# A change to a kernel

A Trainium2 kernel in raw Bass. Each change is traced through the code before it is run; then its result is given, and at the end why.

## The inputs

From the reference program:

~~~python
kernel_name = 'mk_sandwich_d1_jaxref_r8_d1a82f'
~~~

The reference program's inputs, by name, type and shape:

~~~text
L0_attn_x: float32 [8, 512, 128]
L0_attn_Wq: float32 [128, 128]
L0_attn_Wk1: float32 [128, 128]
L0_attn_Wk2: float32 [128, 128]
L0_attn_Wv: float32 [128, 128]
L0_attn_Wo: float32 [128, 128]
L0_attn_lambda_logit: float32 [16]
L0_ffn_gate_w: float32 [8, 128]
L0_ffn_w1: float32 [8, 128, 352]
L0_ffn_w2: float32 [8, 352, 128]
L0_ffn_w3: float32 [8, 128, 352]
L0_ffn_sw1: float32 [128, 192]
L0_ffn_sw2: float32 [192, 128]
L0_ffn_sw3: float32 [128, 192]
~~~

## The kernel

This version passes the check below. Parts that the changes do not touch are left out, as marked.

~~~python
import concourse.bass as bass
from concourse import mybir
from contextlib import ExitStack
def diff_attention_moe_layer(nc, x, Wq, Wk1, Wk2, Wv, Wo, lam, gate_w, w1, w2, w3, sw1, sw2, sw3, out):
    fp32, bf16 = mybir.dt.float32, mybir.dt.bfloat16
    ALU, ACT, AX = mybir.AluOpType, mybir.ActivationFunctionType, mybir.AxisListType
    B, T, D = x.shape
    P = 128
    H = lam.shape[0]
    HD = D // H
    NJ = T // P
    G = 4
    NG = H // G
    STEPS = NJ * NG
    SLOTS = STEPS * G
    E, _, HID = w1.shape
    SH = sw1.shape[1]
    SCALE = float(HD) ** -0.5
    EPS = 1e-5
# ... lines 20 to 50 stand in the diff
        def sb(name, shape, dt=fp32):
            return ctx.enter_context(nc.sbuf_tensor(name, shape, dt))
        def bank(name):
            return ctx.enter_context(nc.psum_tensor(name, [P, 512], fp32))
        def sem(name):
            return ctx.enter_context(nc.semaphore(name))
        stacks = [sb(n, [KR, H, T], bf16) for n in ("q_stack", "k1_stack", "k2_stack")]
        ex = sb("ex", [P, 2, 2, G, T])
# ... lines 59 to 68 stand in the diff
        xin, n1T, xres = sb("xin", [P, NJ, D]), sb("n1T", [P, T]), sb("xres", [P, NJ, D])
        qf = sb("qf", [P, 3, T])
        parts = sb("parts", [P, 3, PARTS, T], bf16)
        osb = sb("osb", [P, NG, P])
        on = sb("on", [P, H, HD])
        ao, n2, onT = (osb[:, i, :] for i in range(3))
        wT = sb("wT", [P, 5, P])
        gT = sb("gT", [P, E])
        ident = sb("ident", [P, P])
        identb, maskb = sb("identb", [P, P], bf16), sb("maskb", [P, P], bf16)
        maskf = sb("maskf", [P, P])
        nlam = sb("nlam", [P, H])
# ... lines 81 to 87 stand in the diff
        mv = {k: sb(f"mv_{k}", [P, NJ, 2]) for k in kinds}
        ve = {k: sb(f"ve_{k}", [P, NJ]) for k in kinds}
        rstd = {k: sb(f"rstd_{k}", [P, NJ]) for k in kinds}
        lg, sc, se = sb("lg", [P, NJ, E]), sb("sc", [P, NJ, E]), sb("se", [P, NJ])
        m8, lmx = sb("m8", [P, NJ, 8]), sb("lmx", [P, NJ])
# ... lines 93 to 98 stand in the diff
        names = """
        ld_w ld_ffn ld_x ld_xres ld_lam pool_consts lam_exp
        s_full s_free nm_ready last_exps x_ready t_full t_evac
        proj_full proj_evac o_full o_evac  y_full h1_full h3_full h1c_ready acc_done n2t_ready n2_ready
        st_in st_att st_x1 st_out rs_in rs_att rs_x1 rs_out n1_ready xin_free xres_free
        parts_ready parts_stored parts_free stack_in_use stack_free logits_ready gexp_ready
        out_ready out_stored dve_chain pool_chain pe_setup
        qf_mono p_mono y_mono g_mono""".split()
        q = {n: sem(n) for n in names}
        stack_loaded = [sem(f"stack_loaded{g}") for g in range(NG)]
        q.update({f"stack_loaded{g}": s for g, s in enumerate(stack_loaded)})
        class Tally:
# ... lines 111 to 114 left out
            def next(self, name, k=1):
                self.n[name] = self.n.get(name, 0) + k
                return self.n[name]
            def wait(self, name, k=1):
                v = self.next(name, k)
                if v > 0:
                    self.eng.wait_ge(q[name], v)
            def rebase(self):
                for name, v in self.n.items():
                    if v > 0:
                        self.eng.wait_ge(q[name], v)
                        self.eng.sem_inc(q[name], -v)
                    self.n[name] = min(v, 0)
        def p_base(b):
# ... lines 129 to 135 stand in the diff
            with eng.Fori(1, B - 1) as b:
                f(b, True, True, True)
            f(B - 1, True, True, False)
            f(B, False, True, False)
        def fills(n):
# ... lines 141 to 154 stand in the diff
        @block.sync
        def _(sp):
            t = Tally(sp)
            def store_parts_and_stack(wait_free):
# ... lines 159 to 165 left out
                for g in range(NG):
                    if wait_free:
                        t.wait("stack_free")
                    hs = slice(G * g, G * (g + 1))
                    for i in range(PARTS):
                        for jj in range(PARTS):
                            r = (PARTS * i + jj) * HD
                            sp.dma_start(stacks[0][r:r + HD, hs, :],
# ... lines 174 to 183 left out
            load_rows(xin, 0).then_inc(q["ld_x"], 16)
            for i, w in enumerate((Wq, Wk1, Wk2, Wv, Wo)):
                sp.dma_start(wload[:, i * P:(i + 1) * P], w).then_inc(q["ld_w"], 16)
            sp.dma_start(wload[0:E, 5 * P:6 * P], gate_w).then_inc(q["ld_w"], 16)
            load_rows(xres, 0).then_inc(q["ld_xres"], 16)
            store_parts_and_stack(False)
            def body(b, attn, prev, nxt):
                if nxt:
                    t.wait("xin_free")
                    load_rows(xin, b + 1).then_inc(q["ld_x"], 16)
# ... lines 194 to 208 left out
        def _(pool):
            t = Tally(pool)
            gp = nc.gpsimd
            pool.sem_inc(q["out_stored"], 16)
            def chain(ins):
                ins.then_inc(q["pool_chain"], 1)
                t.wait("pool_chain")
# ... lines 216 to 219 left out
            def inv_sqrt(kind, cols, done):
                t.wait("st_" + kind)
                chain(gp.tensor_scalar(ve[kind][:, cols], mv[kind][:, cols, 1], EPS, 0.0, ALU.add, ALU.add))
                n = cols.stop - cols.start
                gp.tensor_tensor(rstd[kind][:, cols], ve[kind][:, cols], half[:, 0:n], ALU.pow).then_inc(done, 1)
            gp.memset(half[:], -0.5)
            gp.memset(ident[:], 0.0)
            chain(gp.memset(maskf[:], 0.0))
            gp.affine_select(out=ident[:, :], in_=ident[:, :], compare_op=ALU.not_equal, fill=1.0, base=0,
                             pattern=[[-1, P]], channel_multiplier=1)
            gp.affine_select(out=maskf[:, :], in_=maskf[:, :], compare_op=ALU.is_ge, fill=-3.0e38, base=0,
                             pattern=[[-1, P]], channel_multiplier=1).then_inc(q["pool_consts"], 1)
            gp.memset(w1s[:], 0.0)
            chain(gp.memset(w3s[:], 0.0))
            for src, sh, dst in ((w1, sw1, w1s), (w3, sw3, w3s)):
                flat = dst[:, 2:, :].rearrange("p (e c) n -> p e (c n)", e=E)
                pool.dma_start(flat[:, :, 0:HID], src.rearrange("e d h -> d e h")).then_inc(q["ld_ffn"], 16)
                pool.dma_start(dst[:, 0:2, :].rearrange("p c n -> p (c n)")[:, 0:SH], sh).then_inc(q["ld_ffn"], 16)
# ... lines 238 to 246 stand in the diff
                    t.wait("parts_free")
                wait_mono("qf_mono", 3 * b + (m + 1))
                chain(gp.tensor_scalar(parts[:, m, 0, :], qf[:, m, :], 1.0, 0.0, ALU.mult, ALU.add))
                chain(gp.tensor_tensor(qf[:, m, :], qf[:, m, :], parts[:, m, 0, :], ALU.subtract))
                chain(gp.tensor_scalar(parts[:, m, 1, :], qf[:, m, :], 1.0, 0.0, ALU.mult, ALU.add))
                gp.tensor_tensor(parts[:, m, 2, :], qf[:, m, :], parts[:, m, 1, :],
                                 ALU.subtract).then_inc(q["parts_ready"], 1)
            for m in range(3):
                split(0, m, False)
            t.rebase()
            def body(b, attn, prev, nxt):
# ... lines 258 to 275 stand in the diff
                        if e == 0:
                            t.wait("out_stored", 16)
                            gp.tensor_scalar(yacc[:, :, :], yexp[:, 0, :, :], 1.0, 0.0, ALU.mult,
                                             ALU.add).then_inc(q["acc_done"], 1)
                        else:
                            chain(gp.memset(pool_cell[:, :], 0.0))
                            gp.tensor_tensor(yacc[:, :, :], yacc[:, :, :], yexp[:, e % 2, :, :],
                                             ALU.add).then_inc(q["acc_done"], 1)
                    if nxt and s == STATS_SLOT:
                        inv_sqrt("in", slice(0, NJ), q["rs_in"])
                    if nxt and s in SPLIT_SLOTS:
                        m = SPLIT_SLOTS.index(s)
                        split(b + 1, m, m == 0)
                    if prev and s == FINAL_STATS:
# ... lines 290 to 301 stand in the diff
        @block.scalar
        def _(act):
            t = Tally(act)
            act.dma_start(nlam[:, :], lam.partition_broadcast(P)).then_inc(q["ld_lam"], 16)
            act.wait_ge(q["ld_lam"], 16)
            nc.scalar.activation(nlam[:, :], nlam[:, :], ACT.Exp, scale=-1.0).then_inc(q["lam_exp"], 1)
            act.wait_ge(q["pool_consts"], 1)
            nc.scalar.copy(identb[:, :], ident[:, :])
            nc.scalar.copy(maskb[:, :], maskf[:, :]).then_inc(q["pe_setup"], 1)
            def evac(dst, src):
                t.wait("t_full")
                return nc.scalar.copy(dst, src)
            evac(wT[:, 0:4, :].rearrange("p a b -> p (a b)"), TB[:, :]).then_inc(q["t_evac"], 1)
            t.wait("t_full")
            nc.scalar.copy(wT[:, 4, :], TB[:, 0:P])
            nc.scalar.copy(gT[:, :], TB[:, P:P + E]).then_inc(q["t_evac"], 1)
            def evac_proj(dst, src, done, scale=1.0):
                t.wait("proj_full")
                if scale == 1.0:
                    nc.scalar.copy(dst, src).then_inc(q[done], 1)
                else:
                    nc.scalar.mul(dst, src, scale).then_inc(q[done], 1)
            def evac_n1():
                evac_proj(n1T[:, :], H3B[:, :], "proj_evac")
            def evac_qk(m):
                evac_proj(qf[:, m, :], (H1B, H3B)[m % 2][:, :], "qf_mono", SCALE if m == 0 else 1.0)
            evac_n1()
            for m in range(3):
                evac_qk(m)
            t.rebase()
            def exps(n, i, last):
                par, N = n % 2, P * (n // NG + 1)
                f = first_fill[n] + i * len(fills(n))
                for mats in fills(n):
                    t.wait("nm_ready")
                    for c, m in enumerate(mats):
                        ins = nc.scalar.activation(ex[:, par, m, i, 0:N], S[f % RING][:, c * N:(c + 1) * N],
                                                   ACT.Exp, bias=nm[:, par, i, m:m + 1], scale=1.0,
                                                   accum_out=Z[:, par, m, i:i + 1])
                    ins.then_inc(q["last_exps"] if last and f >= FILLS - RING else q["s_free"], 1)
                    f += 1
            def evac_x(n, i):
                N = P * (n // NG + 1)
                evac(xT[:, i, 0:N], TB[:, 0:N]).then_inc(q["t_evac"], 1)
            def body(b, attn, prev, nxt):
                gb = p_base(b)
                for s in range(SLOTS):
                    n, i = s // G, s % G
# ... lines 350 to 359 stand in the diff
                        evac_proj(vpad[:, :, :, 0:HD].rearrange("p a b c -> p (a b) c"),
                                  H1B[:, :].rearrange("p (a c) -> p a c", c=HD), "proj_evac")
                    if nxt and s == N1_SLOT:
# ... lines 363 to 377 stand in the diff
                                             ACT.Exp).then_inc(q["gexp_ready"], 1)
                t.rebase()
            bodies(act, body)
        @block.vector
        def _(dve):
            t = Tally(dve)
            v = nc.vector
            def chain(ins):
                ins.then_inc(q["dve_chain"], 1)
                t.wait("dve_chain")
            def note(ins):
                ins.then_inc(q["dve_chain"], 1)
                return t.next("dve_chain")
            def after(mark):
                dve.wait_ge(q["dve_chain"], mark)
            def stats(kind, src, cols):
                for c, a in zip(cols, src):
                    m = note(v.bn_stats(bst[kind][:, c, :], a))
                after(m)
# ... lines 397 to 407 left out
            def ln_in_stats():
                t.wait("ld_x", 16)
                stats("in", [xin[:, j, :] for j in range(NJ)], range(NJ))
            def ln_in_apply():
                t.wait("rs_in")
                for j in range(NJ):
                    ins = normalise(xin[:, j, :], xin[:, j, :], "in", j)
# ... lines 415 to 418 left out
            chain(v.tensor_scalar(nlam[:, :], nlam[:, :], 1.0, None, ALU.add))
            chain(v.reciprocal(nlam[:, :], nlam[:, :]))
            chain(v.tensor_scalar(nlam[:, :], nlam[:, :], -1.0, None, ALU.mult))
            t.rebase()
            def row_max(n, i):
                par, N = n % 2, P * (n // NG + 1)
                f = first_fill[n] + i * len(fills(n))
                for mats in fills(n):
                    t.wait("s_full")
                    v.tensor_reduce(nm[:, par, i, mats[0]:mats[-1] + 1],
# ... lines 429 to 492 stand in the diff
                        fence()
                        v.tensor_copy(n2T[:, :], n2T_new[:, :]).then_inc(q["n2t_ready"], 1)
                        v.tensor_copy(x1[:, :, :], x1_new[:, :, :])
            def read_logits(jt):
                t.wait("y_full")
                v.tensor_copy(lg[:, jt, :], YB[:, 0:E]).then_inc(q["y_mono"], 1)
            def router_exp():
                fence()
                chain(v.tensor_reduce(lmx[:, :], lg[:, :, :], AX.X, ALU.max))
                v.tensor_tensor(lg[:, :, :], lg[:, :, :], lmx[:, :].unsqueeze(2).broadcast_to([P, NJ, E]),
                                ALU.subtract).then_inc(q["logits_ready"], 1)
            def router_top2():
                t.wait("gexp_ready")
                chain(v.tensor_reduce(se[:, :], sc[:, :, :], AX.X, ALU.add))
                chain(v.reciprocal(se[:, :], se[:, :]))
                chain(v.tensor_tensor(sc[:, :, :], sc[:, :, :], se[:, :].unsqueeze(2).broadcast_to([P, NJ, E]), ALU.mult))
                for j in range(NJ):
                    m = note(v.max(m8[:, j, :], sc[:, j, :]))
                after(m)
                second = m8[:, :, 1:2].broadcast_to([P, NJ, E])
                v.tensor_tensor(gtv[:, :, :], sc[:, :, :], second, ALU.is_gt)
                v.tensor_tensor(cgt[:, :], m8[:, :, 0], m8[:, :, 1], ALU.is_gt)
                m = note(v.tensor_tensor(eqv[:, :, :], sc[:, :, :], second, ALU.is_equal))
                after(m)
                m = note(v.tensor_copy(comb[:, :, :], eqv[:, :, :]))
                after(m)
                chain(v.tensor_tensor(comb[:, :, 0], eqv[:, :, 0], cgt[:, :], ALU.add))
                flat = "p a b -> p (a b)"
                chain(v.tensor_tensor_scan(cum[:, :, :].rearrange(flat), keep[:, :, :].rearrange(flat),
                                           comb[:, :, :].rearrange(flat), 0.0, ALU.mult, ALU.add))
                chain(v.scalar_tensor_tensor(out=eqv[:, :, :].rearrange(flat), in0=cum[:, :, :].rearrange(flat),
                                             scalar=2.0, in1=eqv[:, :, :].rearrange(flat),
                                             op0=ALU.is_le, op1=ALU.mult))
                chain(v.tensor_tensor(gtv[:, :, :], gtv[:, :, :], eqv[:, :, :], ALU.add))
                chain(v.tensor_tensor(comb[:, :, :], gtv[:, :, :], sc[:, :, :], ALU.mult))
# ... lines 528 to 546 stand in the diff
                        if e >= 2:
                            dve.wait_ge(q["acc_done"], e - 1)
                        dst = yexp[:, e % 2, :, :]
                        src = YB[:, :].rearrange("p (j d) -> p j d", j=NJ)
                        if e == 0:
                            v.tensor_copy(dst, src).then_inc(q["y_mono"], 1)
# ... lines 553 to 571 stand in the diff
                    if nxt and s == APPLY_SLOT:
                        ln_in_apply()
                    if prev and s == FINAL_STATS:
                        dve.wait_ge(q["acc_done"], NE)
                        t.next("acc_done", NE)
                        stats("out", [yacc[:, j, :] for j in range(NJ)], range(NJ))
                    if prev and s == FINAL_APPLY:
                        t.wait("rs_out")
                        for j in range(NJ):
                            m = note(normalise(yacc[:, j, :], yacc[:, j, :], "out", j))
                        after(m)
                        v.tensor_tensor(yacc[:, :, :], yacc[:, :, :], x1[:, :, :],
                                        ALU.add).then_inc(q["out_ready"], 1)
# ... lines 585 to 587 left out
        def _(pe):
            t = Tally(pe, [("t_evac", 1), ("s_free", RING)])
            mm, tr = nc.tensor.matmul, nc.tensor.transpose
# ... lines 591 to 597 left out
            for i in range(4):
                last = tr(TB[:, i * P:(i + 1) * P], wload[:, i * P:(i + 1) * P], ident[:, :])
            last.then_inc(q["t_full"], 1)
            t_fill_wait()
            tr(TB[:, 0:P], wload[:, 4 * P:5 * P], ident[:, :])
            tr(TB[:, P:P + E], wload[0:E, 5 * P:6 * P], ident[0:E, 0:E]).then_inc(q["t_full"], 1)
            def n1_transposes():
                t.wait("n1_ready")
                for j in range(NJ):
                    last = tr(H3B[:, j * P:(j + 1) * P], xin[:, j, :], ident[:, :])
                last.then_inc(q["proj_full"], 1)
            def project(m, b):
                bank, half_t = (H1B, H3B)[m % 2], T // 2
                if m == 2:
                    pe.wait_ge(q["qf_mono"], 3 * b + 1)
                first = mm(bank[:, 0:half_t], wT[:, m, :], n1T[:, 0:half_t], start=True, stop=True)
                if m == 0:
                    first.then_inc(q["xin_free"], 1)
                mm(bank[:, half_t:T], wT[:, m, :], n1T[:, half_t:T], start=True, stop=True).then_inc(q["proj_full"], 1)
            n1_transposes()
            t.wait("proj_evac")
# ... lines 619 to 622 left out
            def scores(n, i, signal=None):
                j, h = n // NG, G * (n % NG) + i
                N = P * (j + 1)
                f = first_fill[n] + i * len(fills(n))
                for mats in fills(n):
                    t.wait("s_free")
                    for c, m in enumerate(mats):
                        first = mm(S[f % RING][:, c * N:(c + 1) * N], stacks[0][:, h, j * P:(j + 1) * P],
                                   stacks[1 + m][:, h, 0:N], start=True, stop=False)
# ... lines 632 to 634 left out
                        last = mm(S[f % RING][:, (c + 1) * N - P:(c + 1) * N], identb[:, :], maskb[:, :],
                                  start=False, stop=True)
                    last.then_inc(q["s_full"], 1)
                    f += 1
            def transposes(m, h, src, signal=None):
                t.wait("x_ready")
                t_fill_wait()
                for c in range(m // NG + 1):
                    last = tr(TB[:, c * P:(c + 1) * P], src[:, h, c * P:(c + 1) * P], ident[:, :])
                    if signal and c == 0:
                        last.then_inc(q[signal], 1)
                last.then_inc(q["t_full"], 1)
            def values(n):
                j, g = n // NG, n % NG
                t_fill_keep()
                for c in range(j + 1):
                    for i in range(G):
                        last = mm(OB[32 * i:32 * i + 32, g * P:(g + 1) * P], vpad[:, c, G * g + i, :],
                                  xT[:, i, c * P:(c + 1) * P], start=(c == 0), stop=(c == j))
                if g == NG - 1:
                    last.then_inc(q["o_full"], 1)
            def body(b, attn, prev, nxt):
                pb, yb = p_base(b), y_base(b)
                yn = 0
                def y_wait():
                    nonlocal yn
                    first = isinstance(b, int) and b == 0 and yn == 0
                    if not first:
                        pe.wait_ge(q["y_mono"], yb + yn)
# ... lines 664 to 702 stand in the diff
                                      start=True, stop=True)
                        last.then_inc(q["proj_full"], 1)
                    if nxt and s == N1_SLOT:
                        n1_transposes()
                    if attn and s == QK_SLOTS[0]:
                        t.wait("proj_evac", 2 if nxt else 1)
                    if nxt and s in QK_SLOTS:
                        project(QK_SLOTS.index(s), b + 1)
                    if prev and s in down_at:
                        e = down_at[s]
# ... lines 713 to 738 stand in the diff
        'L0_ffn_gate_w', 'L0_ffn_w1', 'L0_ffn_w2', 'L0_ffn_w3', 'L0_ffn_sw1', 'L0_ffn_sw2', 'L0_ffn_sw3']
_OUT = ((8, 512, 128), 'float32')
def kernel(**inputs):
# ... lines 742 to 747 left out
    for name in _INS:
        a = _np.ascontiguousarray(inputs[name])
        arrays[name] = a
        args.append(nc.dram_tensor(name, a.shape, _mybir.dt.from_np(a.dtype), kind="ExternalInput").ap())
# ... lines 752 to 755 left out
~~~

## The check

Each version is built for the chip and then run in the instruction-level simulator with its race detector on. The run must end, and the outputs must be finite and agree with the reference within bounds. A version can fail by a data race, a semaphore race, a deadlock, NaN or inf, wrong values, a read of memory that it has not written, or a refusal by the build. The simulator fills memory that was never written with NaN and refuses most reads of bytes that still belong to an earlier tile.

## Change 1, to the kernel above

~~~diff
--- before.py
+++ after.py
@@ -20,31 +20,47 @@
     PARTS = 3
     KR = PARTS * PARTS * HD
     RING = 3
-    groups = [[(0, P), (P, SH - P)]] + [[(0, P), (P, P), (2 * P, HID - 2 * P)] for _ in range(E)]
-    items = [(e, c, rows) for e, ch in enumerate(groups) for c, (_, rows) in enumerate(ch)]
-    NI = len(items)
-    last_item = {e: k for k, (e, _, _) in enumerate(items)}
+    groups = [[P, SH - P]] + [[P, P, HID - 2 * P] for _ in range(E)]
+    chunks = [(e, c, rows) for e, ch in enumerate(groups) for c, rows in enumerate(ch)]
+    NC, NI, HT = len(chunks), 2 * len(chunks), T // 2
+    items = [(e, c, rows, half) for e, c, rows in chunks for half in range(2)]
     NE = len(groups)
-    FIRST_SLOT, LAST_SLOT = 16, 55
-    weight = lambda s: s // (G * NG) + 1
-    span = sum(weight(s) for s in range(FIRST_SLOT, LAST_SLOT))
-    item_at, acc = {}, 0
-    for s in range(FIRST_SLOT, LAST_SLOT + 1):
-        k = len(item_at)
-        if k < NI and acc * (NI - 1) >= k * span:
-            item_at[s] = k
-        acc += weight(s)
-    assert len(item_at) == NI
-    slot_of = {k: s for s, k in item_at.items()}
-    gate_at = {slot_of[k] + 1: k for k in range(NI)}
-    DOWN_LAG = 3
-    down_at = {slot_of[last_item[e]] + DOWN_LAG: e for e in range(NE)}
-    comb_at = {slot_of[last_item[e]] + DOWN_LAG + 1: e for e in range(NE)}
-    V_SLOT = 7
-    N1_SLOT, QK_SLOTS, SPLIT_SLOTS = 8, (9, 11, 13), (14, 19, 24)
-    STATS_SLOT, APPLY_SLOT = 2, 5
+    first_item = [min(k for k in range(NI) if items[k][0] == e) for e in range(NE)]
+    last_item = [max(k for k in range(NI) if items[k][0] == e) for e in range(NE)]
+    T1, T2, WO, T4, LOGITS = (2, 1), (2, 2), (2, 3), (0, 0), (0, 1)
+    TAIL_FILLS = (T1, T2, WO, T4, LOGITS)
+    def plan(rate):
+        item_at, down_at, k, credit, waiting = {}, {}, 0, 1.0, []
+        for s in range(FIRST_SLOT, SLOTS):
+            n, i = s // G, s % G
+            credit = min(credit + rate * (BASE + n // NG + 1), 3.0)
+            if waiting and waiting[0][1] + DOWN_LAG <= s and (n % NG, i) not in TAIL_FILLS:
+                down_at[s] = waiting.pop(0)[0]
+                continue
+            item_at[s] = []
+            while k < NI and credit >= 1.0 and len(item_at[s]) < 2:
+                if waiting and waiting[0][0] <= items[k][0] - 2:
+                    break
+                item_at[s].append(k)
+                credit -= 1.0
+                if k in last_item:
+                    waiting.append((items[k][0], s))
+                k += 1
+        return item_at, down_at, k == NI and not waiting
+    FIRST_SLOT, DOWN_LAG, BASE, LAST_DOWN = 17, 3, 1.0, 59
+    rate = 0.05
+    while not plan(rate)[2] or max(plan(rate)[1]) > LAST_DOWN:
+        rate += 0.005
+    item_at, down_at, _ = plan(rate)
+    slot_of = {k: s for s, ks in item_at.items() for k in ks}
+    down_slot = {e: s for s, e in down_at.items()}
+    gate_at = {s + 1: ks for s, ks in item_at.items()}
+    comb_at = {s + 1: e for s, e in down_at.items()}
+    assert all(slot_of[first_item[e + 2]] > down_slot[e] for e in range(NE - 2))
     FINAL_STATS, FINAL_APPLY = 61, 63
-    assert max(comb_at) < FINAL_STATS
+    V_SLOT = 8
+    N1_SLOT, QK_SLOTS, SPLIT_SLOTS = 9, (10, 12, 14), (15, 20, 25)
+    STATS_SLOT, APPLY_SLOT = 4, 7
     scratch = nc.dram_tensor("qk_parts", (3, PARTS, HD, H, T), bf16).ap()
     ctx = ExitStack()
     with ctx:
@@ -59,10 +75,10 @@
         xb = sb("xb", [P, G, T])
         xT = sb("xT", [P, G, T])
         vpad = sb("vpad", [P, NJ, H, 32])
-        w1s, w3s = sb("w1s", [P, NI, P]), sb("w3s", [P, NI, P])
-        w2s = sb("w2s", [P, NI, P])
+        w1s, w3s = sb("w1s", [P, NC, P]), sb("w3s", [P, NC, P])
+        w2s = sb("w2s", [P, NC, P])
         gact = sb("gact", [P, 2, 3, T])
-        th, prod = sb("th", [P, 2, T]), sb("prod", [P, 2, T])
+        th, prod = sb("th", [P, 4, HT]), sb("prod", [P, 4, HT])
         n2T_new, n2T = sb("n2T_new", [P, T]), sb("n2T", [P, T])
         x1_new, x1 = sb("x1_new", [P, NJ, D]), sb("x1", [P, NJ, D])
         yacc, yexp = sb("yacc", [P, NJ, D]), sb("yexp", [P, 2, NJ, D])
@@ -81,7 +97,7 @@
         nm = sb("nm", [P, 2, G, 2])
         Z = sb("Z", [P, 2, 2, G])
         rz, cz, nc_ = sb("rz", [P, G]), sb("cz", [P, G]), sb("negc", [P, G])
-        zg, den, rden, sab = sb("zg", [P, 2, G]), sb("den", [P, H]), sb("rden", [P, H]), sb("sab", [P, G])
+        zg, den, rden, sab = sb("zg", [P, 2, G]), sb("den", [P, H]), sb("rden", [P, H]), sb("sab", [P, 2, G])
         half = sb("half", [P, 4])
         kinds = ("in", "att", "x1", "out")
         bst = {k: sb(f"bst_{k}", [P, NJ, 6]) for k in kinds}
@@ -93,6 +109,7 @@
         gtv, eqv, cum, comb = sb("gtv", [P, NJ, E]), sb("eqv", [P, NJ, E]), sb("cum", [P, NJ, E]), sb("comb", [P, NJ, E])
         cgt, keep = sb("cgt", [P, NJ]), sb("keep", [P, NJ, E])
         fence_cell, xres_cell, pool_cell = (sb(f"{n}_cell", [P, 1]) for n in ("fence", "xres", "pool"))
+        x_cell = sb("x_cell", [P, G])
         wload = xT[:, 0:2, :].rearrange("p a b -> p (a b)")
         S = [bank(f"S{i}") for i in range(RING)]
         TB, OB, H1B, H3B, YB = bank("TB"), bank("OB"), bank("H1B"), bank("H3B"), bank("YB")
@@ -129,7 +146,7 @@
             return NI * (b - 1)
         Y_BODY = NE + 5 * NJ
         def y_base(b):
-            return 0 if isinstance(b, int) and b == 0 else b * Y_BODY - (NE + 5 + 1)
+            return 0 if isinstance(b, int) and b == 0 else b * Y_BODY - (NE + 5 + 2)
         block = ctx.enter_context(nc.Block())
         def bodies(eng, f):
             f(0, True, False, True)
@@ -141,14 +158,14 @@
             return [[0, 1]] if n // NG <= 1 else [[0], [1]]
         def x_buffer(m, attn):
             return xb if attn or m < STEPS - 1 else ex[:, m % 2, 0, :, :]
-        def lagged(n, i, attn, prev):
-            m, h = (n - 1, 0) if i == G - 1 else (n - 2, i + 1)
-            return m % STEPS, h, attn if m >= 0 else prev
-        def h_banks(k, attn):
-            return (H1B, H3B) if attn or k % 2 == 0 else (S[0], S[1])
-        def logits_here(n, i, attn, prev):
-            return n % NG == 0 and i == 0 and (prev if n <= NG else attn)
-        TAIL_FILLS = ((2, 0), (2, 1), (2, 2), (3, 3))
+        H_RING = {True: 2, False: 4}
+        def h_regions(k, attn):
+            half = slice(k % 2 * HT, (k % 2 + 1) * HT)
+            h1, h3 = (H1B, H3B) if attn or k % 4 < 2 else (S[0], S[1])
+            return h1[:, half], h3[:, half]
+        def tail_block(n, i, attn, prev):
+            back = 2 if n % NG == 0 else 1
+            return (n // NG - back) % NJ, attn if n // NG >= back else prev
         FILLS = sum(G * len(fills(n)) for n in range(STEPS))
         assert FILLS % RING == 0
         first_fill = [sum(G * len(fills(m)) for m in range(n)) for n in range(STEPS)]
@@ -238,9 +255,9 @@
             w2e = w2s[:, 2:, :].rearrange("p (e c) n -> p e c n", e=E)
             for e, ch in enumerate(groups):
                 src = sw2 if e == 0 else w2[e - 1]
-                for c, (h0, rows) in enumerate(ch):
+                for c, rows in enumerate(ch):
                     dst = w2s[0:rows, c, :] if e == 0 else w2e[0:rows, e - 1, c, :]
-                    pool.dma_start(dst, src[h0:h0 + rows, :]).then_inc(q["ld_ffn"], 16)
+                    pool.dma_start(dst, src[c * P:c * P + rows, :]).then_inc(q["ld_ffn"], 16)
             inv_sqrt("in", slice(0, NJ), q["rs_in"])
             def split(b, m, free):
                 if free:
@@ -258,18 +275,17 @@
                 y, pb = y_base(b), p_base(b)
                 for s in range(SLOTS):
                     n, i = s // G, s % G
-                    tail = (attn or n < NG) and (prev or n >= NG)
+                    _, tail = tail_block(n, i, attn, prev)
                     if tail and n % NG == 2 and i == 3:
                         inv_sqrt("att", slice(0, 1), q["rs_att"])
-                    if tail and n % NG == 3 and i == 1:
+                    if tail and n % NG == 3 and i == 2:
                         inv_sqrt("x1", slice(0, 1), q["rs_x1"])
-                    if prev and s in gate_at:
-                        k = gate_at[s]
-                        e, c, rows = items[k]
+                    for k in gate_at.get(s, ()) if prev else ():
+                        e, c, _, half = items[k]
                         pool.wait_ge(q["p_mono"], pb + (k + 1))
-                        chain(gp.tensor_tensor(th[:, k % 2, :], th[:, k % 2, :], prod[:, k % 2, :], ALU.mult))
-                        gp.tensor_tensor(gact[:, e % 2, c, :], th[:, k % 2, :], prod[:, k % 2, :],
-                                         ALU.add).then_inc(q["g_mono"], 1)
+                        chain(gp.tensor_tensor(th[:, k % 4, :], th[:, k % 4, :], prod[:, k % 4, :], ALU.mult))
+                        gp.tensor_tensor(gact[:, e % 2, c, half * HT:(half + 1) * HT], th[:, k % 4, :],
+                                         prod[:, k % 4, :], ALU.add).then_inc(q["g_mono"], 1)
                     if prev and s in comb_at:
                         e = comb_at[s]
                         wait_mono("y_mono", y + (y_index(attn, prev, e) + 1))
@@ -290,12 +306,11 @@
                         inv_sqrt("out", slice(0, NJ), q["rs_out"])
                 t.rebase()
             def y_index(attn, prev, e):
-                s_e = slot_of[last_item[e]] + DOWN_LAG
+                s_e = down_slot[e]
                 count = e
                 for s in range(s_e + 1):
                     n, i = s // G, s % G
-                    tail = (attn or n < NG) and (prev or n >= NG)
-                    count += (tail and (n % NG, i) in TAIL_FILLS) + logits_here(n, i, attn, prev)
+                    count += tail_block(n, i, attn, prev)[1] and (n % NG, i) in TAIL_FILLS
                 return count
             bodies(pool, body)
             pool.wait_ge(q["out_stored"], 16)
@@ -350,10 +365,9 @@
                     if attn:
                         exps(n, i, not nxt)
                     haveC = attn if n >= 2 else prev
-                    m, h, have = lagged(n, i, attn, prev)
-                    if have:
-                        evac_x(m, h)
-                    if haveC and i == 3 and n % NG == 1:
+                    if haveC:
+                        evac_x((n - 2) % STEPS, i)
+                    if tail_block(n, i, attn, prev)[1] and (n % NG, i) == (2, 0):
                         t.wait("o_full")
                         nc.scalar.copy(osb[:, :, :].rearrange("p a b -> p (a b)"), OB[:, :]).then_inc(q["o_evac"], 1)
                     if attn and s == V_SLOT:
@@ -363,15 +377,14 @@
                         evac_n1()
                     if nxt and s in QK_SLOTS:
                         evac_qk(QK_SLOTS.index(s))
-                    if prev and s in item_at:
-                        k = item_at[s]
-                        if k >= 2:
-                            act.wait_ge(q["g_mono"], gb + (k - 1))
+                    for k in item_at.get(s, ()) if prev else ():
+                        if k >= 4:
+                            act.wait_ge(q["g_mono"], gb + (k - 3))
                         t.wait("h1_full")
-                        h1_bank, _ = h_banks(k, attn)
-                        nc.scalar.activation(th[:, k % 2, :], h1_bank[:, :], ACT.Tanh, scale=0.5)
-                        nc.scalar.mul(prod[:, k % 2, :], h1_bank[:, :], 0.5).then_inc(q["h1c_ready"], 1)
-                    if prev and s == NG * G + 1:
+                        h1, _ = h_regions(k, attn)
+                        nc.scalar.activation(th[:, k % 4, :], h1, ACT.Tanh, scale=0.5)
+                        nc.scalar.mul(prod[:, k % 4, :], h1, 0.5).then_inc(q["h1c_ready"], 1)
+                    if prev and s == NG * G + 2:
                         t.wait("logits_ready")
                         nc.scalar.activation(sc[:, :, :].rearrange("p a b -> p (a b)"),
                                              lg[:, :, :].rearrange("p a b -> p (a b)"),
@@ -429,64 +442,58 @@
                                     S[f % RING][:, 0:len(mats) * N].rearrange("p (m n) -> p m n", n=N),
                                     AX.X, ALU.max, negate=True).then_inc(q["nm_ready"], 1)
                     f += 1
-            def coefs_and_abs_sums(n, haveB, haveC):
-                m, par = (n - 1) % STEPS, (n - 1) % 2
-                g = m % NG
-                if haveB:
-                    note(v.reciprocal(rz[:, :], Z[:, par, 1, :]))
-                    note(v.tensor_scalar(zg[:, par, :], Z[:, par, 0, :], 1e-6, None, ALU.mult))
-                    note(v.tensor_tensor(cz[:, :], nlam[:, G * g:G * g + G], Z[:, par, 0, :], ALU.mult))
-                if haveC:
-                    if not haveB:
-                        note(v.memset(fence_cell[:, :], 0.0))
-                    N = P * ((n - 2) % STEPS // NG + 1)
-                    after(t.n["dve_chain"])
-                    src = x_buffer((n - 2) % STEPS, haveB)
-                    note(v.tensor_reduce(sab[:, :], src[:, :, 0:N], AX.X, ALU.add, apply_absolute_value=True))
-                if haveB:
-                    if not haveC:
-                        after(t.n["dve_chain"])
-                    mark = note(v.tensor_tensor(nc_[:, :], cz[:, :], rz[:, :], ALU.mult))
-                    after(mark)
+            def coefs(m):
+                par, g = m % 2, m % NG
+                note(v.reciprocal(rz[:, :], Z[:, par, 1, :]))
+                note(v.tensor_tensor(cz[:, :], nlam[:, G * g:G * g + G], Z[:, par, 0, :], ALU.mult))
+                mark = note(v.tensor_scalar(zg[:, par, :], Z[:, par, 0, :], 1e-6, None, ALU.mult))
+                after(mark)
+                mark = note(v.tensor_tensor(nc_[:, :], cz[:, :], rz[:, :], ALU.mult))
+                after(mark)
+            def abs_sum(m, h, src):
+                after(t.n["dve_chain"])
+                note(v.tensor_reduce(sab[:, m % 2, h:h + 1], src[:, h, 0:P * (m // NG + 1)], AX.X, ALU.add,
+                                     apply_absolute_value=True))
             def denominators(m):
                 g = m % NG
                 after(t.n["dve_chain"])
-                note(v.tensor_tensor(den[:, G * g:G * g + G], sab[:, :], zg[:, m % 2, :], ALU.max))
+                note(v.tensor_tensor(den[:, G * g:G * g + G], sab[:, m % 2, :], zg[:, m % 2, :], ALU.max))
             def combine(m, h, dst):
                 par, N = m % 2, P * (m // NG + 1)
                 v.scalar_tensor_tensor(out=dst[:, h, 0:N], in0=ex[:, par, 1, h, 0:N],
                                        scalar=nc_[:, h:h + 1], in1=ex[:, par, 0, h, 0:N],
                                        op0=ALU.mult, op1=ALU.add).then_inc(q["x_ready"], 1)
-            def tail_slot(n, i):
-                jt = (n // NG - 1) % NJ
+            def tail_slot(n, i, jt):
                 if n % NG == 2 and i == 0:
                     after(t.n["dve_chain"])
-                    chain(v.reciprocal(rden[:, :], den[:, :]))
+                    note(v.reciprocal(rden[:, :], den[:, :]))
+                if (n % NG, i) == T1:
+                    after(t.n["dve_chain"])
                     t.wait("y_full")
                     v.tensor_tensor(on[:, :, :], YB[:, :].rearrange("p (h d) -> p h d", d=32)[:, :, 0:HD],
                                     rden[:, :].unsqueeze(2).broadcast_to([P, H, HD]),
                                     ALU.mult).then_inc(q["y_mono"], 1)
-                if n % NG == 2 and i == 1:
+                if (n % NG, i) == T2:
                     t.wait("y_full")
                     v.tensor_copy(onT[:, :], YB[:, 0:P]).then_inc(q["y_mono"], 1)
-                if n % NG == 2 and i == 2:
+                if (n % NG, i) == WO:
                     t.wait("y_full")
                     v.tensor_copy(ao[:, :], YB[:, 0:D]).then_inc(q["y_mono"], 1)
                     fence()
                     stats("att", [ao[:, :]], [0])
-                if n % NG == 3 and i == 0:
+                if n % NG == 3 and i == 1:
                     t.wait("rs_att")
                     chain(normalise(ao[:, :], ao[:, :], "att", 0))
                     if jt == 0:
                         t.wait("ld_xres", 16)
                     chain(v.tensor_tensor(x1_new[:, jt, :], ao[:, :], xres[:, jt, :], ALU.add))
                     stats("x1", [x1_new[:, jt, :]], [0])
-                if n % NG == 3 and i == 2:
+                if n % NG == 3 and i == 3:
                     t.wait("rs_x1")
                     normalise(n2[:, :], x1_new[:, jt, :], "x1", 0).then_inc(q["n2_ready"], 1)
                     if jt == NJ - 1:
                         v.memset(xres_cell[:, :], 0.0).then_inc(q["xres_free"], 1)
-                if n % NG == 3 and i == 3:
+                if (n % NG, i) == T4:
                     t.wait("y_full")
                     v.tensor_copy(n2T_new[:, jt * P:(jt + 1) * P], YB[:, 0:P]).then_inc(q["y_mono"], 1)
                     if jt == NJ - 1:
@@ -528,19 +535,28 @@
             def body(b, attn, prev, nxt):
                 for s in range(SLOTS):
                     n, i = s // G, s % G
-                    tail = (attn or n < NG) and (prev or n >= NG)
+                    jt, tail = tail_block(n, i, attn, prev)
                     haveB, haveC = attn if n >= 1 else prev, attn if n >= 2 else prev
                     if attn:
                         row_max(n, i)
-                    if i == 2:
-                        if haveB and not attn:
+                    m, h, have = (n - 1, 0, haveB) if i == 3 else (n - 2, i + 1, haveC)
+                    if have:
+                        abs_sum(m % STEPS, h, x_buffer(m % STEPS, attn))
+                    if haveB and i == 2:
+                        if not attn:
                             t.wait("last_exps", RING)
-                        coefs_and_abs_sums(n, haveB, haveC)
+                        coefs((n - 1) % STEPS)
                     m, h, have = (n - 1, i - 2, haveB) if i >= 2 else (n - 2, i + 2, haveC)
                     if have:
                         combine(m % STEPS, h, x_buffer(m % STEPS, attn))
+                        note(v.memset(x_cell[:, h % G:h % G + 1], 0.0))
                     if haveC and i == 3:
                         denominators((n - 2) % STEPS)
+                    for k in gate_at.get(s, ()) if prev else ():
+                        t.wait("h1c_ready")
+                        t.wait("h3_full")
+                        v.tensor_tensor(prod[:, k % 4, :], prod[:, k % 4, :], h_regions(k, attn)[1],
+                                        ALU.mult).then_inc(q["p_mono"], 1)
                     if prev and s in comb_at:
                         e = comb_at[s]
                         t.wait("y_full")
@@ -553,19 +569,13 @@
                         else:
                             v.tensor_tensor(dst, src, comb[:, :, e - 1:e].broadcast_to([P, NJ, D]),
                                             ALU.mult).then_inc(q["y_mono"], 1)
-                    if prev and s in gate_at:
-                        k = gate_at[s]
-                        t.wait("h1c_ready")
-                        t.wait("h3_full")
-                        v.tensor_tensor(prod[:, k % 2, :], prod[:, k % 2, :], h_banks(k, attn)[1][:, :],
-                                        ALU.mult).then_inc(q["p_mono"], 1)
                     if tail:
-                        tail_slot(n, i)
-                    if logits_here(n, i, attn, prev):
-                        read_logits((n // NG - 2) % NJ)
-                    if prev and s == NG * G + 1:
+                        tail_slot(n, i, jt)
+                        if (n % NG, i) == LOGITS:
+                            read_logits(jt)
+                    if prev and s == NG * G + 2:
                         router_exp()
-                    if prev and s == NG * G + 3:
+                    if prev and s == NG * G + 4:
                         router_top2()
                     if nxt and s == STATS_SLOT:
                         ln_in_stats()
@@ -664,39 +674,38 @@
                     yn += 1
                 for s in range(SLOTS):
                     n, i = s // G, s % G
-                    tail = (attn or n < NG) and (prev or n >= NG)
+                    jt, tail = tail_block(n, i, attn, prev)
                     haveC = attn if n >= 2 else prev
-                    jt = (n // NG - 1) % NJ
+                    haveD = attn if n >= 3 else prev
                     if attn:
                         if n < NG and i == 0:
                             t.wait(f"stack_loaded{n}", 16 * PARTS * (PARTS + 2))
                         scores(n, i, "stack_in_use" if nxt and n == NG - 1 and i == 0 else None)
-                    if tail and n % NG == 2 and i == 0:
+                    if tail and (n % NG, i) == T1:
                         y_wait()
                         t.wait("o_evac")
                         for g in range(NG):
                             last = tr(YB[:, g * P:(g + 1) * P], osb[:, g, :], ident[:, :])
                         last.then_inc(q["y_full"], 1)
-                    if tail and n % NG == 2 and i == 1:
+                    if tail and (n % NG, i) == T2:
                         y_wait()
                         tr(YB[:, 0:P], on[:, :, :].rearrange("p h d -> p (h d)"), ident[:, :]).then_inc(q["y_full"], 1)
-                    if tail and n % NG == 2 and i == 2:
+                    if tail and (n % NG, i) == WO:
                         y_wait()
                         mm(YB[:, 0:D], onT[:, :], wT[:, 4, :], start=True, stop=True).then_inc(q["y_full"], 1)
-                    if tail and n % NG == 3 and i == 3:
+                    if tail and (n % NG, i) == T4:
                         y_wait()
                         t.wait("n2_ready")
                         tr(YB[:, 0:P], n2[:, :], ident[:, :]).then_inc(q["y_full"], 1)
-                    if logits_here(n, i, attn, prev):
+                    if tail and (n % NG, i) == LOGITS:
                         y_wait()
-                        jl = (n // NG - 2) % NJ
-                        mm(YB[:, 0:E], n2T_new[:, jl * P:(jl + 1) * P], gT[:, :], start=True,
+                        mm(YB[:, 0:E], n2T_new[:, jt * P:(jt + 1) * P], gT[:, :], start=True,
                            stop=True).then_inc(q["y_full"], 1)
-                    if haveC and i == 3:
-                        values((n - 2) % STEPS)
-                    m, h, have = lagged(n, i, attn, prev)
-                    if have:
-                        transposes(m, h, x_buffer(m, attn), "stack_free" if nxt and n >= STEPS - NG and i == 3 else None)
+                    if haveD and i == 0:
+                        values((n - 3) % STEPS)
+                    if haveC:
+                        m = (n - 2) % STEPS
+                        transposes(m, i, x_buffer(m, attn), "stack_free" if nxt and n >= STEPS - NG and i == 3 else None)
                     if attn and s == V_SLOT:
                         for j in range(NJ):
                             last = mm(H1B[:, j * P:(j + 1) * P], n1T[:, j * P:(j + 1) * P], wT[:, 3, :],
@@ -713,26 +722,25 @@
                         y_wait()
                         pe.wait_ge(q["g_mono"], pb + (last_item[e] + 1))
                         for j in range(NJ):
-                            for c, (_, rows) in enumerate(groups[e]):
-                                k = last_item[e] - len(groups[e]) + 1 + c
+                            for c, rows in enumerate(groups[e]):
                                 last = mm(YB[:, j * P:(j + 1) * P], gact[0:rows, e % 2, c, j * P:(j + 1) * P],
-                                          w2s[0:rows, k, :], start=(c == 0), stop=(c == len(groups[e]) - 1))
+                                          w2s[0:rows, first_item[e] // 2 + c, :],
+                                          start=(c == 0), stop=(c == len(groups[e]) - 1))
                         last.then_inc(q["y_full"], 1)
-                    if prev and s in item_at:
-                        k = item_at[s]
+                    for k in item_at.get(s, ()) if prev else ():
                         if k == 0:
                             t.wait("n2t_ready")
                             if nxt:
                                 pe.wait_ge(q["qf_mono"], 3 * (b + 1) + 3)
-                        elif attn:
-                            pe.wait_ge(q["p_mono"], pb + k)
-                        elif k >= 2:
-                            pe.wait_ge(q["p_mono"], pb + (k - 1))
-                        h1_bank, h3_bank = h_banks(k, attn)
-                        mm(h1_bank[:, :], w1s[:, k, :], n2T[:, :], start=True, stop=True).then_inc(q["h1_full"], 1)
-                        mm(h3_bank[:, :], w3s[:, k, :], n2T[:, :], start=True, stop=True).then_inc(q["h3_full"], 1)
+                        if k >= H_RING[attn]:
+                            pe.wait_ge(q["p_mono"], pb + (k + 1 - H_RING[attn]))
+                        h1, h3 = h_regions(k, attn)
+                        half = items[k][3]
+                        n2_half = n2T[:, half * HT:(half + 1) * HT]
+                        mm(h1, w1s[:, k // 2, :], n2_half, start=True, stop=True).then_inc(q["h1_full"], 1)
+                        mm(h3, w3s[:, k // 2, :], n2_half, start=True, stop=True).then_inc(q["h3_full"], 1)
                 if attn and not prev:
-                    pe.wait_ge(q["ld_ffn"], 16 * (4 + NI))
+                    pe.wait_ge(q["ld_ffn"], 16 * (4 + NC))
                 t.rebase()
             bodies(pe, body)
 _INS = ['L0_attn_x', 'L0_attn_Wq', 'L0_attn_Wk1', 'L0_attn_Wk2', 'L0_attn_Wv', 'L0_attn_Wo', 'L0_attn_lambda_logit',
~~~

### Trace

**Step 1. Hunks.**
- Constants: items become (chunk, half of T). `NC` counts chunks, `NI = 2*NC`, `HT = 256`. `plan` builds `item_at` (lists) and `down_at`; `gate_at` and `comb_at` are built from them. V, N1, QK, split, stats and apply slots move.
- Buffers: `w1s/w3s/w2s` sized by `NC`; `th`, `prod` become a ring of four halves; `sab` gains a parity; `x_cell` is new.
- `y_base` offset becomes `NE + 7`; `h_banks` becomes `h_regions` (half banks of H1B/H3B, or S0/S1); `tail_block` replaces `logits_here`, and `lagged` is removed.
- Pool: w2 offsets, gate per half, x1 `inv_sqrt` slot, `y_index`.
- ACT: `evac_x` at (n-2, i), OB evacuation at (2,0), half-bank tanh and mul, router exp at slot 18.
- DVE: `coefs`, per-head `abs_sum`, tail slots, gates before combs.
- PE: `values` at (n-3), transposes at (n-2, i), `H_RING` waits, `ld_ffn` count.

**Step 2. Sizes and indices.** T=512 and D=128 give NJ=4; NG=4 is implied by `osb` evacuating a 512-column bank as NG×128, so there are 64 slots. Items run chunk first, then half, so `k // 2` is the chunk and `first_item[e] // 2 + c` the w2 block. The loads number two pairs plus `NC` w2 copies, as `16 * (4 + NC)` expects. The names `half` in Pool's and PE's `body` are local; `inv_sqrt` is a sibling function and still sees the tensor.

**Step 3. Does `y_mono` still count?** In body 0, T1, T2 and WO fire at n//4 = 1, 2, 3 (nine), and T4 and LOGITS at n//4 = 2, 3 (four): 13. `Y_BODY - (NE + 7)` = NE + 20 - NE - 7 = 13. A full body has 12 + 8 + NE. A down never shares a tail slot (`not in TAIL_FILLS`), and at slot s+1 DVE runs comb before `tail_slot`, so PE and DVE take YB in the same order. `y_index` counts the same events up to `s_e`. The counts agree.

**Step 4. Can xb be overwritten before its transpose?** `combine(n-1, 0)` at (n,2) overwrites the head transposed at (n,0). `row_max(n,2)` waits on scores PE issues after that transpose, and matmuls complete in program order. In the last body there are no scores: `combine(14,3)` at (0,1) overwrites head 3 of step 13, transposed by PE at (15,3) after its scores. DVE's slot (0,0) performs T4, whose `t.wait("y_full")` comes from a PE transpose issued after all of the previous body. That closes it.

**Step 5. `abs_sum`, `sab`, `den`.** Head 0 of n-1 is combined at (n,2) and summed at (n,3); head 3 is combined at (n+1,1) and summed at (n+1,2). Each combine is followed by `note(v.memset(x_cell...))`, and `after(t.n["dve_chain"])` precedes each sum. `denominators(n-2)` at (n,3) reads the other `sab` parity from the sum just issued. `rden` is noted at (2,0), and T1 at (2,1) begins with `after`.

**Step 6. xT, OB, vpad, osb.** `values(n-3)` at i==0 precedes the first transpose refilling xT, with `t_fill_keep()` before it (its body is left out). With n%4==2 it signals `o_full`; ACT copies OB in that slot; T1 waits `o_evac` at (2,1), before the next `values` at (3,0). At slot 8, `values(15)` is issued before the V projection, whose `proj_full` gates ACT's write of vpad. `n2` aliases `osb[:,1,:]`: it is written at (3,3), transposed at (0,0), and overwritten only after `o_full` at (2,0), later on PE. These orders hold.

**Step 7. Router and FFN inputs.** T4 for jt=3 falls at slot 16, LOGITS at 17, `router_exp` at 18, ACT's exp at 18, `router_top2` at 20. Item 0 at slot 17 waits `n2t_ready`. The `gact` reuse is covered by `slot_of[first_item[e + 2]] > down_slot[e]` and PE order. `th/prod[k % 4]` waits `g_mono >= gb + k - 3`, meaning items through k-4 are finished.

**Step 8. Deadlock?** Item k, issued in slot s with k+1, needs items through k-2; item k+1 needs those through k-1. At most two share a slot, so k-1 was issued by slot s-1 at the latest and its gate runs by DVE slot s, whose scores PE has already issued. A down at s needs gates at s-2 or earlier. Pool's `st_x1` at (3,2) comes from DVE (3,1), and `rs_x1` is used at (3,3). No cycle shows.

**Step 9. Is each H bank handed over before PE writes it again?** In attention bodies `h_regions` returns H1B and H3B, columns 0:256 for even k and 256:512 for odd k. The guard is `if k >= H_RING[attn]: pe.wait_ge(q["p_mono"], pb + (k + 1 - H_RING[attn]))`, with a ring of 2.
- k=0 writes H1B[0:256], signals `h1_full`, then writes H3B[0:256].
- k=1 has no `p_mono` wait and writes H1B[256:512], while ACT, released by the first `h1_full`, may run `Tanh` and `mul` on H1B[0:256].
- k=2 waits for one gate, item 0. Item 1 may still be read by ACT in H1B[256:512], and by DVE in H3B[256:512], while PE writes columns 0:256 of both.

The bytes are disjoint, but the bank and all four partition quadrants are shared.

**Step 10. Does another wait order them?** The old guard in attention bodies was `pe.wait_ge(q["p_mono"], pb + k)`: every earlier item consumed by DVE, itself after `h1c_ready`. It is removed. Between two items in one slot's list PE has no other wait, so h1(k+1) follows h3(k) at once on its queue. ACT's read of item k waits only for the first matmul. For items in different slots, `s_free` on scores concerns other banks and does not require item k's ACT or DVE read to have finished.

**Step 11. Does sharing a bank matter?** The Trainium skill's PSUM page says two engines on one bank × quadrant at the same time raise `PSUM_COLLISION` even at disjoint columns, that the hardware does not arbitrate, and that semaphores must guard by bank. Accumulation bits are harmless here, since every H matmul has `start=True, stop=True`. The concurrent access is not: PE write against ACT read on H1B, PE write against DVE read on H3B. The printed handovers of the earlier version are by whole bank: S ring, TB, YB, OB and, outside attention, H1B/H3B against S0/S1. Nothing printed there relied on half-bank sharing.

**Step 12. Last body.** A ring of four gives k=0,1 to H1B/H3B and k=2,3 to S0/S1. The same overlap exists between k and k+1 within a pair. S0/S1 are free, because DVE waited `last_exps` before producing `n2t_ready`.

**Step 13. Weighing.** Byte-level data flow, counters and deadlock checks close. The remaining fault is the half-bank ring: PE's write of item k+1 and the ACT or DVE read of item k touch one PSUM bank with no order, from items 0 and 1 of the first body with `prev`. A detector that judges only by overlapping bytes would let it through; one that treats bank sharing as conflict stops there. The forecast is a data race in the form of a PSUM bank conflict.

Verdict before the run: it fails with a data race (chance of passing: 40 in 100).

### Result

The version failed with a data race.

~~~text
PsumBankConflict: PSUM bank conflict (core 0): Activation READ(H1B) and the earlier PE WRITE(H1B) both use PSUM bank 5, partitions 0-31, and nothing orders them: the earlier instruction is PE instruction #745 and engine Activation is only synchronized with PE instructions through #743.
Prior Instruction I-7551 :  PE Matmult out=[dt.float32@H1B_set+256:[[512, 128], [1, 256]]] in=[dt.float32@n2T_set+256:[[512, 128], [1, 256]], dt.float32@w1s_set:[[3328, 128], [1, 128]]] start_tensor_calc=True stop_tensor_calc=True tile_size=(128, 128) tile_position=(0, 0)  update:S[h1_full]++1
Current Instruction I-2089 : ACT Activation wait:S[h1_full]>=1 out=[dt.float32@th_set:[[1024, 128], [1, 256]]] in=[dt.float32@H1B_set:[[512, 128], [1, 256]], 0, 0.5, 0] func=ActivationFunctionType.Tanh 
~~~

## Trying a fix

Step 9 found this: item 0's `Tanh` reads `H1B` columns 0:256, ordered only through PE #743, while #745 writes item 1's `H1B+256`. The repair gives neighbouring items different banks, and finishes both matmuls of an item before ACT reads. Steps 10 to 12 hold too.

~~~diff
--- before.py
+++ after.py
@@ -161,7 +161,6 @@
         H_RING = {True: 2, False: 4}
         def h_regions(k, attn):
-            half = slice(k % 2 * HT, (k % 2 + 1) * HT)
-            h1, h3 = (H1B, H3B) if attn or k % 4 < 2 else (S[0], S[1])
-            return h1[:, half], h3[:, half]
+            hb = (H1B, H3B, S[0], S[1])[k % H_RING[attn]]
+            return hb[:, 0:HT], hb[:, HT:T]
         def tail_block(n, i, attn, prev):
             back = 2 if n % NG == 0 else 1
@@ -738,6 +737,6 @@
                         half = items[k][3]
                         n2_half = n2T[:, half * HT:(half + 1) * HT]
+                        mm(h3, w3s[:, k // 2, :], n2_half, start=True, stop=True).then_inc(q["h3_full"], 1)
                         mm(h1, w1s[:, k // 2, :], n2_half, start=True, stop=True).then_inc(q["h1_full"], 1)
-                        mm(h3, w3s[:, k // 2, :], n2_half, start=True, stop=True).then_inc(q["h3_full"], 1)
                 if attn and not prev:
                     pe.wait_ge(q["ld_ffn"], 16 * (4 + NC))
~~~

Each item owns one bank. `h1_full` now follows both matmuls, DVE reads after `h1c_ready`, and the existing `p_mono` wait covers item k-2, or k-4 in the last body, which is the bank's previous user. The ring depths and counts stay. `S[0]` and `S[1]` are idle by then because of `last_exps`. The remaining risk is a second fault hidden by the early stop, in the moved slots or in the left-out lines. Chance of passing: 76 in 100.

The patched version passed the check.

The run confirms the patched version under the check, not on a chip. It cures the fault and keeps half-width items and both ring depths. ACT can no longer read an item's h1 while PE computes its h3; with both in one bank, that order is needed. The first try's "Steps 10 to 12 hold too" is too wide: in attention bodies, item k+1 with k>=1 does wait on `p_mono`, as `pb + k`.

## Why change 1 failed

The rule that decides is bank × quadrant, not bytes: by the Trainium skill's PSUM page, two engines there at once collide even at disjoint columns, without arbitration. A chip would be harmed whenever the accesses overlap in time (not run). Before the change, items had whole banks, and each later item in an attention body waited for `p_mono` at `pb + k`, which covers every earlier item.

The trace in hindsight. The forecast was right. Steps 9 and 11 decided it, with the missing wait and the bank rule.

Step 10 overreaches: "PE has no other wait, so h1(k+1) follows h3(k) at once". In attention bodies that holds for k=0 only; for k>=1, item k+1 executes `pe.wait_ge` on `p_mono` at `pb + k`. That wait covers items through k-1, not item k, so the hazard stands. In the last body item k+1 has such a wait from k=3 on, at `pb + (k - 2)`, and it does not cover item k either. Step 10's last sentence holds for items in neighbouring slots. Over a wider gap in an attention body, the `s_free` wait of `scores` can reach an `exps` that ACT issues after its own reads of item k, and then it does order those reads of ACT.

The result settles step 13's doubt: the detector judges by bank and partitions, not by overlapping bytes. Step 9's conflict of DVE against PE on H3B follows from the same code, though no message names it; the patched version removes it with the same bank assignment. Step 6 rested partly on `t_fill_keep()`, whose body is left out.

To carry over. When a ring is refined from whole PSUM banks to half banks, check that every access by one engine to one half is ordered with every access by another engine to the other half on the same partition quadrants, because the conflict is counted per bank and quadrant and not per byte.
